# A change to a kernel

A Trainium2 kernel in Tile for eight cores. Each change is traced through the code before it is run; then its result is given, and at the end why.

## The inputs

From the reference program:

~~~python
kernel_name = 'mk_adaln_d1_jaxref_r8_604416'
~~~

The reference program's inputs, by name, type and shape, before any split over the cores:

~~~text
L0_attn_x: bfloat16 [32, 256, 128]
L0_attn_w_qkv: bfloat16 [384, 128]
L0_attn_b_qkv: bfloat16 [384]
L0_attn_w1_write: bfloat16 [64, 128]
L0_attn_w2_write: bfloat16 [64, 128]
L0_attn_w1_read: bfloat16 [64, 128]
L0_attn_w2_read: bfloat16 [64, 128]
L0_attn_w_out: bfloat16 [128, 128]
L0_attn_b_out: bfloat16 [128]
L0_attn_decay_logits: bfloat16 [16]
L0_attn_bias_scale: bfloat16 [16]
L0_ffn_Wg: bfloat16 [128, 8]
L0_ffn_W1: bfloat16 [8, 128, 256]
L0_ffn_W2: bfloat16 [8, 128, 256]
L0_ffn_W3: bfloat16 [8, 256, 128]
L0_c: bfloat16 [32, 128]
L0_wmod: bfloat16 [128, 768]
~~~

## The kernel

This version passes the check below.

~~~python
from concourse import mybir
import concourse.bass as bass
A = mybir.AluOpType
AF = mybir.ActivationFunctionType
AX = mybir.AxisListType
F = mybir.dt.float32
BF = mybir.dt.bfloat16
HF = mybir.dt.float16
SH = ("core_a", "core_b", "hbm")
def input_shard_spec():
    return {"L0_attn_x": (SH, None, None), "L0_c": (SH, None)}
def bcast(ap, axis, n):
    ap = ap.unsqueeze(axis)
    shape = list(ap.shape)
    shape[axis] = n
    return ap.to_broadcast(shape)
def kernel(tc, ins, outs):
    nc = tc.nc
    V, S, G, T = nc.vector, nc.scalar, nc.gpsimd, nc.tensor
    NB = 4
    x_d = ins["L0_attn_x"]
    out_v = outs[0].rearrange("(r b) (p n) d -> b p r (n d)", r=8, n=2)
    from contextlib import ExitStack
    with ExitStack() as es:
        cp = es.enter_context(tc.sbuf_pool(name="const", bufs=1))
        wk = es.enter_context(tc.sbuf_pool(name="work", bufs=2))
        big = es.enter_context(tc.sbuf_pool(name="big", bufs=3))
        dr = es.enter_context(tc.tile_pool(name="dram", bufs=1, space=bass.MemoryType.DRAM))
        ET = mybir.EngineType
        ms = es.enter_context(ExitStack())
        ms.enter_context(tc.manual_schedule(engines={ET.PE, ET.Activation, ET.DVE, ET.Pool, ET.SP}))
        x = cp.tile([128, NB, 2, 128], BF, name="x")
        def load_x(eng, b0, b1):
            eng.dma_start(out=x[:, b0:b1].rearrange("p b n d -> p b (n d)"), in_=x_d[b0:b1].rearrange("b (p n) d -> p b (n d)", n=2))
        c_sb = cp.tile([4, 128], BF, name="c_sb")
        wmod = cp.tile([128, 768], BF, name="wmod")
        wraw = cp.tile([128, 5, 128], BF, name="wraw")
        load_x(nc.sync, 0, 1)
        S.dma_start(out=c_sb[:], in_=ins["L0_c"][:, :])
        S.dma_start(out=wmod[:], in_=ins["L0_wmod"][:, :])
        S.preload_act_table_set("natural_log_exp_and_others")
        G.dma_start(out=wraw[:, 0:3, :], in_=ins["L0_attn_w_qkv"].rearrange("(s p) d -> p s d", p=128))
        for i, nm in enumerate(["w1_read", "w2_read", "w1_write", "w2_write"]):
            nc.sync.dma_start(out=wraw[64 * (i % 2):64 * (i % 2) + 64, 3 + i // 2, :], in_=ins["L0_attn_" + nm][:, :])
        bq = cp.tile([128, 384], BF, name="bq")
        V.memset(bq[:], 0.0)
        nc.sync.dma_start(out=bq[0:1, :], in_=ins["L0_attn_b_qkv"][:].unsqueeze(0))
        dl = cp.tile([128, 2, 16], BF, name="dl")
        nc.sync.dma_start(out=dl[:, 0, :], in_=ins["L0_attn_decay_logits"][:].partition_broadcast(128))
        nc.sync.dma_start(out=dl[:, 1, :], in_=ins["L0_attn_bias_scale"][:].partition_broadcast(128))
        load_x(nc.sync, 1, 4)
        woT = cp.tile([128, 128], BF, name="woT")
        nc.sync.dma_start_transpose(woT[:].unsqueeze(1), ins["L0_attn_w_out"][:, :])
        bout = cp.tile([1, 128], BF, name="bout")
        wg = cp.tile([128, 8], BF, name="wg")
        w1 = cp.tile([128, 8, 256], BF, name="w1")
        w2 = cp.tile([128, 8, 256], BF, name="w2")
        w3 = cp.tile([128, 8, 2, 128], BF, name="w3")
        gbo = cp.tile([128, NB, 128], HF, name="gbo")
        tieb = cp.tile([128, 8], F, name="tieb")
        mhalf = cp.tile([128, 2], F, name="mhalf")
        euler = cp.tile([128, 2], F, name="euler")
        nc.sync.dma_start(out=bout[:], in_=ins["L0_attn_b_out"][:].unsqueeze(0))
        nc.sync.dma_start(out=wg[:], in_=ins["L0_ffn_Wg"][:, :])
        nc.sync.dma_start(out=w3[:].rearrange("p e k d -> p (e k) d"), in_=ins["L0_ffn_W3"].rearrange("e (k p) d -> p (e k) d", p=128))
        ident = cp.tile([128, 128], BF, name="ident")
        G.memset(ident[:].bitcast(F), 0.0)
        G.affine_select(ident[:], ident[:], pattern=[[1, 128]], compare_op=A.not_equal, fill=1.0, base=0, channel_multiplier=-1)
        epst = cp.tile([128, 1], F, name="epst")
        V.memset(epst[:], 1e-5)
        onesb = cp.tile([128, 1], BF, name="onesb")
        V.memset(onesb[:], 1.0)
        row0 = cp.tile([128, 128], HF, name="row0")
        V.memset(row0[:], 0.0)
        V.memset(row0[0:1, :], 1.0)
        hT = [cp.tile([128, 257], HF, name=f"hT{b}") for b in range(NB)]
        for b in range(NB):
            V.memset(hT[b][:, 0:1], 0.0)
        identh = cp.tile([128, 128], HF, name="identh")
        K2 = [cp.tile([128, 8, 128], BF, name=f"K2_{i}") for i in range(2)]
        x1 = [cp.tile([128, 2, 128], F, name=f"x1_{b}") for b in range(NB)]
        h2T = [cp.tile([128, 256], HF, name=f"h2T{b}") for b in range(NB)]
        hw = [cp.tile([128, 8, 256], BF, name=f"hw{b}") for b in range(NB)]
        ys = [cp.tile([128, 256], BF, name=f"ys{b}") for b in range(NB)]
        ev = [cp.tile([128, 8, 256], BF, name=f"ev{b}") for b in range(NB)]
        WB = [cp.tile([128, 8, 256], BF, name=f"wb{i}") for i in range(2)]
        gab = cp.tile([128, NB, 2, 128], F, name="gab")
        wo = cp.tile([128, NB, 128], HF, name="wo")
        mod = cp.tile([128, 6, 4], F, name="mod")
        wqkvT = cp.tile([128, 384], BF, name="wqkvT")
        wl = cp.tile([128, 2, 2, 6, 16], BF, name="wl")
        fac = cp.tile([128, 2, 2, 16], F, name="fac")
        wmf = cp.tile([128, 2, 128], F, name="wmf")
        scT = cp.tile([128, 4], F, name="scT")
        scb = cp.tile([128, 4], BF, name="scb")
        rcs = cp.tile([128, NB + 1, 32], F, name="rcs")
        oki = cp.tile([1, 1], mybir.dt.int32, name="oki")
        with tc.psum_pool(name="psU", bufs=1) as pu, tc.psum_pool(name="psA", bufs=1) as ps:
            def mt(shape, dt, name, tag="p"):
                return ps.tile(shape, dt, name=name, tag=tag, bufs={"p": 2, "z": 1}[tag])
            def stats(src, mv, n):
                st = wk.tile([128, n, 6], F, name="st", bufs=3)
                for i in range(n):
                    V.bn_stats(st[:, i, :], src[:, i, :])
                for i in range(n):
                    V.bn_aggr(mv[:, i, :], st[:, i, :])
            xn = [cp.tile([128, 2, 128], HF, name=f"xn{b}") for b in range(NB)]
            mv1 = cp.tile([128, NB, 2, 2], F, name="mv1")
            rs1 = cp.tile([128, NB, 2], F, name="rs1")
            nm1 = cp.tile([128, NB, 2], F, name="nm1")
            def norm1(b0, b1, E):
                for b in range(b0, b1):
                    stats(x[:, b], mv1[:, b], 2)
                rs, nm = rs1[:, b0:b1].rearrange("p b n -> p (b n)"), nm1[:, b0:b1].rearrange("p b n -> p (b n)")
                mv = mv1[:, b0:b1].rearrange("p b n s -> p (b n) s")
                if b0:
                    yield
                S.activation(rs, mv[:, :, 1], AF.Ln, bias=epst[:])
                S.activation(rs, rs, AF.Exp, scale=-0.5)
                yield
                V.scalar_tensor_tensor(nm, mv[:, :, 0], -1.0, rs, op0=A.mult, op1=A.mult)
                for b in range(b0, b1):
                    for n in range(2):
                        E.tensor_scalar(xn[b][:, n, :], x[:, b, n, :], rs1[:, b, n:n + 1], nm1[:, b, n:n + 1], op0=A.mult, op1=A.add)
                yield
            ctp = mt([128, 4], BF, "ctp")
            T.transpose(ctp[:], c_sb[:], ident[0:4, 0:4])
            ce = cp.tile([128, 4], F, name="ce")
            S.activation(ce[:], ctp[:], AF.Exp, scale=-1.0)
            n0 = norm1(0, 1, V)
            next(n0)
            V.tensor_scalar_add(ce[:], ce[:], 1.0)
            V.reciprocal(ce[:], ce[:])
            V.tensor_tensor(scb[:], ctp[:], ce[:], op=A.mult)
            V.tensor_tensor(scT[:], ctp[:], ce[:], op=A.mult)
            next(n0)
            mp = mt([128, 6, 4], F, "mp", "z")
            for j in (0, 1, 3, 4):
                T.matmul(mp[:, j, :], lhsT=wmod[:, j * 128:(j + 1) * 128], rhs=scb[:], start=True, stop=True)
            tl = mt([128, 2, 128], BF, "tl")
            for i in range(2):
                T.transpose(tl[:, i, :], wraw[:, 3 + i, :], ident[:])
            mpv = mp[:].rearrange("p (a j) b -> p a j b", a=2)
            mov = mod[:].rearrange("p (a j) b -> p a j b", a=2)
            V.tensor_copy(mov[:, :, 0, :], mpv[:, :, 0, :])
            V.tensor_scalar_add(mov[:, :, 1, :], mpv[:, :, 1, :], 1.0)
            for rw in range(2):
                src = tl[:, rw, :].rearrange("p (w h c) -> p w c h", w=2, c=4)
                for w in range(2):
                    (S.copy if rw else V.tensor_copy)(wl[:, rw, w, 0:4, :], src[:, w])
                    (S.copy if rw else V.tensor_copy)(wl[:, rw, w, 4:6, :], src[:, w, 1:3, :])
            def w_qkv():
                tp = mt([128, 3, 128], BF, "tp", "z")
                for i in range(3):
                    T.transpose(tp[:, i, :], wraw[:, i, :], ident[:])
                S.mul(wqkvT[:, 0:128], tp[:, 0, :], 8 ** -0.5)
                S.copy(wqkvT[:, 128:384], tp[:, 1:3, :].rearrange("p a b -> p (a b)"))
            qtok = [cp.tile([128, 2, 2112], BF, name=f"qtok{i}") for i in range(2)]
            ktok = [cp.tile([128, 2, 8, 128], BF, name=f"ktok{i}") for i in range(2)]
            vtok = [cp.tile([128, 2, 16, 9], HF, name=f"vtok{b}") for b in range(NB)]
            msk = cp.tile([128, 2, 64], BF, name="msk")
            pos = cp.tile([128, 2], F, name="pos")
            G.iota(pos[:], pattern=[[128, 2]], base=-128, channel_multiplier=1, allow_small_or_imprecise_dtypes=True)
            def zero_tok(i):
                for kb in range(2):
                    G.memset(qtok[i][:, kb, 0:2048].rearrange("p (h x) -> p h x", x=128)[:, :, 0:64].bitcast(F), 0.0)
                    G.memset(ktok[i][:, kb, :, 0:64].bitcast(F), 0.0)
            def mask_tok(i, E, kbs=(0, 1)):
                cpy = S.copy if E is S else E.tensor_copy
                for kb in kbs:
                    cpy(qtok[i][:, kb, 0:2048].rearrange("p (h x) -> p h x", x=128)[:, :, 64:128], bcast(msk[:, 0], 1, 16))
                    cpy(ktok[i][:, kb, :, 64:128], bcast(msk[:, 1], 1, 8))
            G.memset(msk[:], 0.0)
            G.memset(msk[:, 1, 0:31], 1.0)
            G.affine_select(msk[:, 0, 0:31], msk[:, 0, 0:31], pattern=[[-4, 31]], compare_op=A.is_ge, fill=-1e36, base=-4, channel_multiplier=1)
            G.affine_select(msk[:, 1, 0:31], msk[:, 1, 0:31], pattern=[[-4, 31]], compare_op=A.is_ge, fill=0.0, base=-4, channel_multiplier=1)
            for j in range(4):
                G.affine_select(msk[:, 0, 31:63], msk[:, 0, 31:63], pattern=[[-4, 32]], compare_op=A.not_equal, fill=2.0 ** (-34 * (j - 2)), base=-j, channel_multiplier=1)
                G.affine_select(msk[:, 1, 31:63], msk[:, 1, 31:63], pattern=[[-4, 32]], compare_op=A.not_equal, fill=-2.0 ** (17 + 34 * (j - 2)), base=-j, channel_multiplier=1)
            zero_tok(0)
            for b in range(NB):
                G.memset(vtok[b][:, :, :, 8:9], 1.0)
            for i in range(2):
                G.memset(K2[i][64:128].rearrange("p i x -> p (i x)").bitcast(F), 0.0)
            lnd = cp.tile([128, 16], F, name="lnd")
            lnc = cp.tile([128, 16], F, name="lnc")
            arg = cp.tile([128, 2, 2, 16], F, name="arg")
            def decay():
                V.tensor_scalar_max(lnd[:], dl[:, 0, :], -40.0)
                S.activation(lnd[:], lnd[:], AF.Exp, scale=-1.0)
                S.activation(lnd[:], lnd[:], AF.Ln, bias=1.0)
                yield
                V.tensor_scalar_min(lnc[:], lnd[:], 0.51)
                yield
                for kb in range(2):
                    G.tensor_scalar(arg[:, kb, 0, :], lnc[:], pos[:, kb:kb + 1], -1.0, op0=A.mult, op1=A.mult)
                    G.tensor_scalar(arg[:, kb, 1, :], lnc[:], pos[:, kb:kb + 1], 1.0, op0=A.mult, op1=A.mult)
                S.activation(fac[:], arg[:], AF.Exp)
                yield
                V.tensor_tensor(fac[:, :, 0, :], fac[:, :, 0, :], bcast(dl[:, 1, :], 1, 2), op=A.mult)
                yield
            def guard_decay():
                G.tensor_scalar(rcs[:, NB, 0:16], lnd[:], 1e20 / 0.51, 1e-20, op0=A.mult, op1=A.add)
                G.tensor_copy(rcs[:, NB, 16:32], rcs[:, NB, 0:16])
            def late_setup():
                V.tensor_copy(identh[:], ident[:])
                G.memset(mhalf[:], -0.5)
                G.memset(euler[:], 2.718281828459045)
                G.iota(tieb[:], pattern=[[1, 8]], base=0, channel_multiplier=0, allow_small_or_imprecise_dtypes=True)
                G.tensor_scalar(tieb[:], tieb[:], -1e-6, 0.0, op0=A.mult, op1=A.add)
                G.memset(gbo[:].bitcast(F), 0.0)
                S.copy(wmf[:], wmod[:].rearrange("p (a j d) -> p a j d", a=2, j=3)[:, :, 2])
                yield
                gp = mt([4, 2, 128], F, "gp", "z")
                for i in range(2):
                    T.matmul(gp[:, i, :], lhsT=scT[:], rhs=wmf[:, i], start=True, stop=True)
                yield
                gm = cp.tile([4, 2, 128], F, name="gm")
                gs = cp.tile([4, 2, 128], F, name="gs")
                gv = cp.tile([4, 2, 128], F, name="gv")
                V.tensor_scalar(gs[:], gp[:], 0.0, 2.0, op0=A.is_ge, op1=A.mult)
                S.copy(gv[:], gp[:])
                V.scalar_tensor_tensor(gm[:], gv[:], -1.0, gv[:], op0=A.mult, op1=A.max)
                V.tensor_scalar_max(gm[:], gm[:], 0.25)
                V.scalar_tensor_tensor(gm[:], gs[:], -1.0, gm[:], op0=A.add, op1=A.mult)
                yield
                gd = dr.tile([4, 256], F, name="gd")
                G.dma_start(out=gd[:], in_=gm[:].rearrange("b a d -> b (a d)"))
                for _ in range(2):
                    yield
                G.dma_start(out=gab[:].rearrange("p b a d -> p (b a d)"), in_=gd[:].rearrange("b x -> (b x)").partition_broadcast(128))
                for _ in range(3):
                    yield
                G.tensor_tensor(gbo[0:1], gab[0:1, :, 0, :], bcast(bout[:], 1, NB), op=A.mult)
                V.tensor_tensor(wo[:], gab[:, :, 0, :], bcast(woT[:], 1, NB), op=A.mult)
                yield
            res = {}
            def q_(v, o):
                return v[..., o:o + 8]
            def proj(b, kb, P, qkv, tag):
                cur = hT[b][:, 1 + 128 * kb:129 + 128 * kb]
                prv = hT[b][:, 128 * kb:128 + 128 * kb]
                pb = mt([128, 2, 6, 2, 16], F, "pb", tag)
                pbv = pb[:].rearrange("p w c r h -> p (w c) r h")
                T.matmul(pbv[:, :, 0, :], lhsT=cur, rhs=wl[:, 0].rearrange("p w c h -> p (w c h)"), start=True, stop=True)
                T.matmul(pbv[:, 6:12, 1, :], lhsT=cur, rhs=wl[:, 1, 1].rearrange("p c h -> p (c h)"), start=True, stop=True)
                T.matmul(pbv[:, 0:6, 1, :], lhsT=prv, rhs=wl[:, 1, 0].rearrange("p c h -> p (c h)"), start=True, stop=True)
                S.copy(P[:].rearrange("p w c k r h -> p (w c) k (r h)")[:, :, kb, :], pbv.rearrange("p w r h -> p w (r h)"))
                pa = mt([128, 384], F, "pa", tag)
                T.matmul(pa[:], lhsT=cur, rhs=wqkvT[:], start=True, stop=False)
                T.matmul(pa[:], lhsT=row0[:], rhs=bq[:], start=False, stop=True)
                if kb == 0:
                    V.tensor_copy(qkv[:, kb, :], pa[:])
                else:
                    S.copy(qkv[:, kb, :], pa[:])
            def phase_p(b):
                E = V
                xp = mt([128, 256], F, "xp")
                xpv = xp[:].rearrange("p (q n) -> p n q", n=2)
                for n in range(2):
                    T.matmul(xpv[:, n, :], lhsT=xn[b][:, n, :], rhs=ident[:], start=True, stop=True)
                if b == 0:
                    w_qkv()
                yield
                V.tensor_scalar(hT[b][:, 1:257], xp[:], mod[:, 1, b:b + 1], mod[:, 0, b:b + 1], op0=A.mult, op1=A.add)
                if b == 0:
                    V.tensor_scalar_mul(bq[0:1, 0:128], bq[0:1, 0:128], 8 ** -0.5)
                yield
                q, k, v = qtok[b % 2], ktok[b % 2], vtok[b]
                P = wk.tile([128, 2, 6, 2, 2, 16], BF, name="P")
                qkv = wk.tile([128, 2, 384], F, name="qkv")
                qv = q[:].rearrange("p k (w y) -> p k w y", w=2)[:, :, :, 0:1024].rearrange("p k w (i x) -> p k w i x", x=128)
                kv = k[:, :, :, 0:64].rearrange("p k i (w x) -> p k w i x", w=2)
                q5 = qkv[:, :, 0:128].rearrange("p k (w i e) -> p k w i e", w=2, e=8)
                k5 = qkv[:, :, 128:256].rearrange("p k (w i e) -> p k w i e", w=2, e=8)
                def split(kb, what="hl"):
                    cpy = S.copy if b == 0 and kb == 1 else G.tensor_copy
                    if "h" in what:
                        for w in range(2):
                            cpy(qv[:, kb, w, :, 0:16].rearrange("p i (r e) -> p i r e", r=2), bcast(q5[:, kb, w], 2, 2))
                            cpy(kv[:, kb, w].rearrange("p i (r e) -> p i r e", r=4)[:, :, 0:3:2, :], bcast(k5[:, kb, w], 2, 2))
                    if "l" not in what:
                        return
                    G.tensor_tensor(q_(qv[:, kb], 16), q5[:, kb], q_(qv[:, kb], 0), op=A.subtract)
                    G.tensor_tensor(q_(kv[:, kb], 8), k5[:, kb], q_(kv[:, kb], 0), op=A.subtract)
                for kb in range(2):
                    proj(b, kb, P, qkv, "p")
                    yield
                p1 = P[:, 0].rearrange("p c k r h -> p c (k r h)")
                p2 = P[:, 1].rearrange("p c k r h -> p c (k r h)")
                L = wk.tile([128, 6, 64], BF, name="L")
                Y = wk.tile([128, 6, 64], BF, name="Y")
                split(0)
                V.tensor_tensor(Y[:, 0:3], p1[:, 1:4], bcast(p2[:, 0], 1, 3), op=A.mult)
                V.tensor_tensor(Y[:, 3:6], p1[:, 3:6], p2[:, 2:5], op=A.mult)
                V.tensor_tensor(L[:, 0:3], bcast(p1[:, 0], 1, 3), p2[:, 1:4], op=A.mult)
                V.tensor_tensor(L[:, 3:6], p1[:, 2:5], p2[:, 3:6], op=A.mult)
                yield
                V.tensor_tensor(L[:], L[:], Y[:], op=A.subtract)
                V.tensor_tensor(Y[:], L[:], L[:], op=A.mult)
                split(1, "hl" if b else "h")
                yield
                if b == 0:
                    split(1, "l")
                ss = wk.tile([128, 64], F, name="ss")
                V.tensor_reduce(ss[:], Y[:].rearrange("p c m -> p m c"), axis=AX.X, op=A.add)
                V.tensor_scalar_max(ss[:], ss[:], 1e-24)
                yield
                S.activation(ss[:], ss[:], AF.Ln)
                S.activation(ss[:], ss[:], AF.Exp, scale=-0.5)
                qk = wk.tile([128, 2, 16, 8], F, name="qk")
                qf = qkv[:, :, 0:128].rearrange("p k (h e) -> p k h e", e=8)
                kf = qkv[:, :, 128:256].rearrange("p k (h e) -> p k h e", e=8)
                V.tensor_tensor(qk[:], qf, kf, op=A.mult)
                yield
                g = wk.tile([128, 2, 2, 16], F, name="g")
                V.tensor_tensor(g[:].rearrange("p k r h -> p (k r h)"), ss[:], fac[:].rearrange("p k r h -> p (k r h)"), op=A.mult)
                Lv = L[:].rearrange("p c (k r w i) -> p k r w i c", k=2, r=2, w=2)
                gv_ = g[:].rearrange("p k r (w i) -> p k r w i", w=2)
                Q = wk.tile([128, 2, 16, 128], BF, name="Q", bufs=3)
                K = wk.tile([128, 2, 8, 128], BF, name="K", bufs=3)
                vd = wk.tile([128, 32, 9], BF, name="vd")
                res[b] = (Q, K, vd)
                for kb in range(2):
                    V.tensor_tensor(kv[:, kb, :, :, 24:27], Lv[:, kb, 1, :, :, 3:6], bcast(gv_[:, kb, 1], 3, 3), op=A.mult)
                    V.tensor_tensor(kv[:, kb, :, :, 27:30], Lv[:, kb, 1, :, :, 0:3], bcast(gv_[:, kb, 1], 3, 3), op=A.mult)
                    V.tensor_tensor(qv[:, kb, :, :, 24:30], Lv[:, kb, 0], bcast(gv_[:, kb, 0], 3, 6), op=A.mult)
                nc.sync.dma_start_transpose(K[:, 0], k[:, 0].rearrange("p i x -> p (i x)"))
                nc.sync.dma_start_transpose(Q[:, 0, 0:8], q[:, 0, 0:1024])
                nc.sync.dma_start_transpose(Q[:, 0, 8:16], q[:, 0, 1024:2048])
                nc.sync.dma_start_transpose(Q[:, 1], q[:, 1, 0:2048])
                nc.sync.dma_start_transpose(K[:, 1], k[:, 1].rearrange("p i x -> p (i x)"))
                yield
                pd = wk.tile([128, 32], F, name="pd")
                V.tensor_reduce(pd[:], qk[:].rearrange("p k h e -> p (k h) e"), axis=AX.X, op=A.add)
                V.tensor_scalar(pd[:], pd[:], -80.0, 80.0, op0=A.max, op1=A.min)
                V.tensor_copy(v[:, :, :, 0:8], qkv[:, :, 256:384].rearrange("p k (h e) -> p k h e", e=8))
                yield
                S.activation(pd[:], pd[:], AF.Exp)
                yield
                G.tensor_tensor(vd[:], v[:].rearrange("p k h e -> p (k h) e"), bcast(pd[:], 2, 9), op=A.mult)
                yield
                V.tensor_copy(K2[b % 2][0:64], K[0:64, 0])
                yield
            TY = ((0, 0), (0, 1), (1, 1))
            su, pt = {}, {}
            def a_su(s):
                b, ty, h0 = s // 6, s % 6 // 2, 8 * (s % 2)
                Q, K, vd = res[b]
                kb, qb = TY[ty]
                ks = K2[b % 2] if ty == 1 else K[:, kb]
                u = su[s] = pu.tile([128, 8, 128], F, name="su", offset=4096 * (s % 2))
                for m in range(8):
                    T.matmul(u[:, m, :], lhsT=ks[:, m, :], rhs=Q[:, qb, h0 + m, :], start=m % 4 == 0, stop=m % 4 == 3, skip_group_check=True)
            def a_exp(s):
                p = pt[s] = big.tile([128, 8, 128], BF, name="pt", bufs=4)
                S.activation(p[:].rearrange("p m q -> p (m q)"), su.pop(s)[:].rearrange("p m q -> p (m q)"), AF.Exp)
            def a_pv(s):
                b, ty, h0 = s // 6, s % 6 // 2, 8 * (s % 2)
                kb, qb = TY[ty]
                if s % 6 == 0:
                    vd = res[b][2]
                    op = res[b, "op"] = ps.tile([128, 2, 16, 9], F, name="op", tag="op", bufs=1)
                    T.matmul(op[:].rearrange("p k h e -> p (k h e)"), lhsT=ident[:], rhs=vd[:].rearrange("p m e -> p (m e)"), start=True, stop=False, skip_group_check=True)
                op, p = res[b, "op"], pt.pop(s)
                for m in range(8):
                    T.matmul(op[:, qb, h0 + m, :], lhsT=p[:, m, :], rhs=vtok[b][:, kb, h0 + m, :], start=False, stop=s % 6 == 5 and m == 7, skip_group_check=True)
            def phase_z(b):
                op = res[b, "op"]
                om = op[:].rearrange("p k h e -> p (k h) e")
                rc = rcs[:, b]
                V.reciprocal(rc, om[:, :, 8])
                o = wk.tile([128, 2, 128], HF, name="o")
                V.tensor_tensor(o[:].rearrange("p k (h e) -> p (k h) e", e=8), om[:, :, 0:8], bcast(rc, 2, 8), op=A.mult)
                yield
                to = mt([128, 2, 128], HF, "to", "z")
                for kb in range(2):
                    T.transpose(to[:, kb, :], o[:, kb, :], identh[:])
                oT = wk.tile([128, 256], HF, name="oT")
                V.tensor_copy(oT[:], to[:].rearrange("p k t -> p (k t)"))
                yield
                wp = mt([128, 2, 128], F, "wp", "z")
                for n in range(2):
                    T.matmul(wp[:, n, :], lhsT=row0[:], rhs=gbo[:, b, :], start=True, stop=False)
                    T.matmul(wp[:, n, :], lhsT=oT[:].rearrange("p (q n) -> p n q", n=2)[:, n, :], rhs=wo[:, b, :], start=False, stop=True)
                V.tensor_tensor(x1[b][:], wp[:], x[:, b], op=A.add)
                mv = wk.tile([128, 2, 2], F, name="mv")
                rs = wk.tile([128, 2], F, name="rs")
                nm = wk.tile([128, 2], F, name="nm")
                stats(x1[b], mv, 2)
                yield
                if b < NB - 1:
                    S.activation(rs[:], mv[:, :, 1], AF.Ln, bias=epst[:])
                    S.activation(rs[:], rs[:], AF.Exp, scale=-0.5)
                else:
                    G.tensor_scalar(rs[:], mv[:, :, 1], 1.0, 1e-5, op0=A.mult, op1=A.add)
                    G.tensor_tensor(rs[:], rs[:], mhalf[:], op=A.pow)
                V.scalar_tensor_tensor(nm[:], mv[:, :, 0], -1.0, rs[:], op0=A.mult, op1=A.mult)
                xn2 = wk.tile([128, 2, 128], HF, name="xn2")
                for n in range(2):
                    V.tensor_scalar(xn2[:, n, :], x1[b][:, n, :], rs[:, n:n + 1], nm[:, n:n + 1], op0=A.mult, op1=A.add)
                yield
                th = mt([128, 2, 128], HF, "th", "z")
                for n in range(2):
                    T.transpose(th[:, n, :], xn2[:, n, :], identh[:])
                V.tensor_scalar(h2T[b][:], th[:].rearrange("p n t -> p (n t)"), mod[:, 4, b:b + 1], mod[:, 3, b:b + 1], op0=A.mult, op1=A.add)
                yield
                lp = mt([128, 2, 8], F, "lp", "z")
                for n in range(2):
                    T.matmul(lp[:, n, :], lhsT=h2T[b][:, 128 * n:128 * n + 128], rhs=wg[:], start=True, stop=True)
                lg = wk.tile([128, 2, 8], F, name="lg")
                V.tensor_tensor(lg[:], lp[:], bcast(tieb[:], 1, 2), op=A.add)
                mx = wk.tile([128, 2, 8], F, name="mx")
                for n in range(2):
                    V.max(mx[:, n, :], lg[:, n, :])
                ed = wk.tile([128, 2], F, name="ed")
                V.tensor_tensor(ed[:], mx[:, :, 1], mx[:, :, 0], op=A.subtract)
                yield
                if b < NB - 1:
                    S.activation(ed[:], ed[:], AF.Exp)
                else:
                    G.tensor_tensor(ed[:], euler[:], ed[:], op=A.pow)
                k1 = wk.tile([128, 2, 8], F, name="k1")
                k2 = wk.tile([128, 2, 8], F, name="k2")
                V.tensor_tensor(k2[:], lg[:], mx[:, :, 1:2].to_broadcast([128, 2, 8]), op=A.is_ge)
                V.tensor_tensor(k1[:], lg[:], mx[:, :, 0:1].to_broadcast([128, 2, 8]), op=A.is_ge)
                wt = wk.tile([128, 3, 2], F, name="wt")
                V.tensor_scalar_add(wt[:, 0], ed[:], 1.0)
                V.reciprocal(wt[:, 0], wt[:, 0])
                V.tensor_tensor(wt[:, 1], ed[:], wt[:, 0], op=A.mult)
                V.tensor_tensor(wt[:, 2], wt[:, 0], wt[:, 1], op=A.subtract)
                cw = wk.tile([128, 2, 8], BF, name="cw")
                V.tensor_tensor(k2[:], k2[:], bcast(wt[:, 1], 2, 8), op=A.mult)
                V.tensor_tensor(k1[:], k1[:], bcast(wt[:, 2], 2, 8), op=A.mult)
                V.tensor_tensor(cw[:], k1[:], k2[:], op=A.add)
                yield
                tcw = mt([8, 2, 128], BF, "tcw", "z")
                for n in range(2):
                    T.transpose(tcw[:, n, :], cw[:, n, :], ident[:])
                cwT = wk.tile([8, 256], BF, name="cwT")
                V.tensor_copy(cwT[:], tcw[:].rearrange("p n t -> p (n t)"))
                cd = dr.tile([8, 256], BF, name=f"cd{b}")
                nc.sync.dma_start(out=cd[:], in_=cwT[:])
                for _ in range(3):
                    yield
                wb = WB[b % 2]
                nc.sync.dma_start(out=wb[:].rearrange("p e t -> p (e t)"), in_=cd[:].rearrange("e t -> (e t)").partition_broadcast(128))
                res[b, "wb"] = wb
                if b < NB - 1:
                    for _ in range(4):
                        yield
                    scale_h(b)
                    yield
            def scale_h(b):
                G.tensor_tensor(hw[b][:], res[b, "wb"][:], bcast(h2T[b][:], 1, 8), op=A.mult)
            M, U = {}, {}
            H = [[cp.tile([128, 2, 256], BF, name=f"{nm}{i}") for nm in ("silu", "hh")] for i in range(3)]
            def m_uv(j):
                if j < 2:
                    U[j] = pu.tile([128, 2, 256], F, name="u", offset=4096 * j), pu.tile([128, 2, 256], F, name="v", offset=4096 * j + 2048)
                uv(j, *U[j % 2])
            def uv(j, u, v):
                b, e = j // 8, j % 8
                for m in range(2):
                    T.matmul(u[:, m, :], lhsT=w1[:, e, 128 * m:128 * m + 128], rhs=h2T[b][:], start=True, stop=True)
                for m in range(2):
                    T.matmul(v[:, m, :], lhsT=w2[:, e, 128 * m:128 * m + 128], rhs=hw[b][:, e, :], start=True, stop=True)
            def m_act(j):
                act(*U[j % 2], *H[j % 3])
            def act(u, v, sl, hh):
                S.activation(sl[:], u[:], AF.Silu)
                V.tensor_tensor(hh[:], sl[:], v[:], op=A.mult)
            def m_y(j):
                b, e = j // 8, j % 8
                if j == 0:
                    M["y", b] = mt([128, 2, 128], F, "yp")
                mm_y(j, M["y", b % 2], H[j % 3][1])
            def mm_y(j, yp, hh):
                e = j % 8
                for m in range(2):
                    for n in range(2):
                        T.matmul(yp[:, n, :], lhsT=hh[:, m, 128 * n:128 * n + 128], rhs=w3[:, e, m, :], start=(e == 0 and n == 0 and m == 0), stop=(e == 7 and m == 1), skip_group_check=True)
            def m_out(b):
                yt = wk.tile([128, 2, 128], F, name="yt")
                V.tensor_tensor(yt[:], M["y", b % 2][:], bcast(gab[:, b, 1, :], 1, 2), op=A.mult)
                (V if b == NB - 1 else G).tensor_tensor(ys[b][:].rearrange("p (n d) -> p n d", n=2), yt[:], x1[b][:], op=A.add)
            def m_slot(j, last):
                if j + 1 <= last:
                    m_uv(j + 1)
                if j >= 1:
                    m_y(j - 1)
                if j <= last:
                    m_act(j)
                if j % 8 == 0 and j:
                    m_out(j // 8 - 1)
            def fallback():
                with tc.sbuf_pool(name="fb", bufs=1) as fp:
                    dm = fp.tile([128, 256], F, name="dm")
                    past = fp.tile([128, 256], F, name="past")
                    neg = fp.tile([128, 256], F, name="neg")
                    G.iota(dm[:], pattern=[[-1, 256]], base=128, channel_multiplier=1, allow_small_or_imprecise_dtypes=True)
                    V.tensor_scalar(past[:], dm[:], 0.0, None, op0=A.is_gt)
                    V.tensor_scalar(neg[:], dm[:], 0.0, -1e30, op0=A.is_lt, op1=A.mult)
                    V.tensor_scalar_max(dm[:], dm[:], 0.0)
                    lf = fp.tile([128, 16], F, name="lf")
                    la = fp.tile([128, 16], F, name="la")
                    V.tensor_scalar_mul(lf[:], dl[:, 0, :], -1.0)
                    V.tensor_tensor(la[:], lf[:], dl[:, 0, :], op=A.max)
                    S.activation(la[:], la[:], AF.Exp, scale=-1.0)
                    S.activation(la[:], la[:], AF.Ln, bias=1.0)
                    V.scalar_tensor_tensor(lf[:], lf[:], 0.0, la[:], op0=A.max, op1=A.add)
                    zr = fp.tile([128, 288], BF, name="zr")
                    G.memset(zr[:], 0.0)
                    for i in range(2):
                        G.memset(qtok[i][:], 0.0)
                    G.memset(ktok[0][:], 0.0)
                    k = ktok[0]
                    qs, ql = [t_[:].rearrange("p k (w y) -> p k w y", w=2)[:, :, :, 0:1024].rearrange("p k w (i x) -> p k w i x", x=128) for t_ in qtok]
                    kv = k[:, :, :, 0:64].rearrange("p k i (w x) -> p k w i x", w=2)
                    for b in range(NB):
                        fb_attn(b, fp, dm, past, neg, lf, zr, qs, ql, kv)
                        for _ in phase_z(b):
                            pass
                    scale_h(NB - 1)
                    for j in range(8):
                        uv(j, *U[1])
                        act(*U[1], *H[j % 3])
                        if j < 7:
                            mm_y(j, M["y", 0], H[j % 3][1])
                    uv(8, *U[0])
            def fb_attn(b, fp, dm, past, neg, lf, zr, qs, ql, kv):
                P = wk.tile([128, 2, 6, 2, 2, 16], BF, name="P")
                qkv = wk.tile([128, 2, 384], F, name="qkv")
                q5 = qkv[:, :, 0:128].rearrange("p k (w i e) -> p k w i e", w=2, e=8)
                k5 = qkv[:, :, 128:256].rearrange("p k (w i e) -> p k w i e", w=2, e=8)
                for kb in range(2):
                    proj(b, kb, P, qkv, "z")
                    for r in range(2):
                        V.tensor_copy(q_(qs[:, kb], 8 * r), q5[:, kb])
                        V.tensor_copy(q_(kv[:, kb], 16 * r), k5[:, kb])
                    V.tensor_tensor(q_(qs[:, kb], 16), q5[:, kb], q_(qs[:, kb], 0), op=A.subtract)
                    V.tensor_tensor(q_(kv[:, kb], 8), k5[:, kb], q_(kv[:, kb], 0), op=A.subtract)
                p1 = P[:, 0].rearrange("p c k r h -> p c (k r h)")
                p2 = P[:, 1].rearrange("p c k r h -> p c (k r h)")
                L = wk.tile([128, 6, 64], BF, name="L")
                Y = wk.tile([128, 6, 64], BF, name="Y")
                V.tensor_tensor(Y[:, 0:3], p1[:, 1:4], bcast(p2[:, 0], 1, 3), op=A.mult)
                V.tensor_tensor(Y[:, 3:6], p1[:, 3:6], p2[:, 2:5], op=A.mult)
                V.tensor_tensor(L[:, 0:3], bcast(p1[:, 0], 1, 3), p2[:, 1:4], op=A.mult)
                V.tensor_tensor(L[:, 3:6], p1[:, 2:5], p2[:, 3:6], op=A.mult)
                V.tensor_tensor(L[:], L[:], Y[:], op=A.subtract)
                V.tensor_tensor(Y[:], L[:], L[:], op=A.mult)
                ss = wk.tile([128, 64], F, name="ss")
                V.tensor_reduce(ss[:], Y[:].rearrange("p c m -> p m c"), axis=AX.X, op=A.add)
                V.tensor_scalar_max(ss[:], ss[:], 1e-24)
                S.activation(ss[:], ss[:], AF.Ln)
                S.activation(ss[:], ss[:], AF.Exp, scale=-0.5)
                g4 = ss[:].rearrange("p (k r h) -> p k r h", k=2, r=2)
                V.tensor_tensor(g4[:, :, 0, :], g4[:, :, 0, :], bcast(dl[:, 1, :], 1, 2), op=A.mult)
                Lv = L[:].rearrange("p c (k r w i) -> p k r w i c", k=2, r=2, w=2)
                gv_ = g4.rearrange("p k r (w i) -> p k r w i", w=2)
                for kb in range(2):
                    V.tensor_tensor(kv[:, kb, :, :, 24:27], Lv[:, kb, 1, :, :, 3:6], bcast(gv_[:, kb, 1], 3, 3), op=A.mult)
                    V.tensor_tensor(kv[:, kb, :, :, 27:30], Lv[:, kb, 1, :, :, 0:3], bcast(gv_[:, kb, 1], 3, 3), op=A.mult)
                    V.tensor_tensor(ql[:, kb, :, :, 24:30], Lv[:, kb, 0], bcast(gv_[:, kb, 0], 3, 6), op=A.mult)
                QS = wk.tile([128, 2, 16, 128], BF, name="Q", bufs=3)
                QL = wk.tile([128, 2, 16, 128], BF, name="Q", bufs=3)
                K = wk.tile([128, 2, 8, 128], BF, name="K", bufs=3)
                for kb in range(2):
                    for dst, t_, w in ((K, ktok[0][:, kb].rearrange("p i x -> p (i x)"), 0), (QS, qtok[0][:, kb], 0), (QS, qtok[0][:, kb], 1), (QL, qtok[1][:, kb], 0), (QL, qtok[1][:, kb], 1)):
                        tz = mt([128, 8, 128], BF, "tz", "z")
                        for i in range(8):
                            T.transpose(tz[:, i, :], t_[:, 1024 * w + 128 * i:1024 * w + 128 * i + 128], ident[:])
                        V.tensor_copy(dst[:, kb, 8 * w:8 * w + 8, :], tz[:])
                op = res[b, "op"] = ps.tile([128, 2, 16, 9], F, name="op", tag="op", bufs=1)
                T.matmul(op[:].rearrange("p k h e -> p (k h e)"), lhsT=ident[:], rhs=zr[:], start=True, stop=False, skip_group_check=True)
                for qb in range(2):
                    j0 = 128 - 128 * qb
                    for h0 in range(0, 16, 2):
                        sd, si = U[1]
                        for m in range(2):
                            for kb in range(qb + 1):
                                j = j0 + 128 * kb
                                T.matmul(sd[:, m, j:j + 128], lhsT=QS[:, qb, h0 + m, :], rhs=K[:, kb, (h0 + m) % 8, :], start=True, stop=True)
                                T.matmul(si[:, m, j:j + 128], lhsT=QL[:, qb, h0 + m, :], rhs=K[:, kb, (h0 + m) % 8, :], start=True, stop=True)
                        W = fp.tile([128, 2, 256], F, name="W")
                        lt = fp.tile([128, 2, 256], F, name="lt")
                        pr = fp.tile([128, 2, 256], BF, name="pr")
                        mx = fp.tile([128, 2], F, name="mxf")
                        n = 256 - j0
                        for m in range(2):
                            V.tensor_scalar(W[:, m, j0:], dm[:, j0:], lf[:, h0 + m:h0 + m + 1], None, op0=A.mult)
                        S.activation(W[:, :, j0:], W[:, :, j0:], AF.Exp, scale=-1.0)
                        V.tensor_tensor(W[:, :, j0:], W[:, :, j0:], bcast(past[:, j0:], 1, 2), op=A.mult)
                        V.tensor_tensor(lt[:, :, j0:], W[:, :, j0:], si[:, :, j0:], op=A.mult)
                        V.tensor_tensor(lt[:, :, j0:], lt[:, :, j0:], sd[:, :, j0:], op=A.add)
                        V.tensor_tensor(lt[:, :, j0:], lt[:, :, j0:], bcast(neg[:, j0:], 1, 2), op=A.add)
                        V.tensor_reduce(mx[:], lt[:, :, j0:], axis=AX.X, op=A.max)
                        V.tensor_tensor(lt[:, :, j0:], lt[:, :, j0:], bcast(mx[:], 2, n), op=A.subtract)
                        S.activation(pr[:, :, j0:], lt[:, :, j0:], AF.Exp)
                        tz = mt([128, 2, 2, 128], BF, "tz", "z")
                        pT = fp.tile([128, 2, 2, 128], BF, name="pT")
                        for m in range(2):
                            for kb in range(qb + 1):
                                T.transpose(tz[:, m, kb, :], pr[:, m, j0 + 128 * kb:j0 + 128 * kb + 128], ident[:])
                        V.tensor_copy(pT[:, :, 0:qb + 1, :], tz[:, :, 0:qb + 1, :])
                        for m in range(2):
                            for kb in range(qb + 1):
                                T.matmul(op[:, qb, h0 + m, :], lhsT=pT[:, m, kb, :], rhs=vtok[b][:, kb, h0 + m, :], start=False, stop=qb == 1 and h0 == 14 and m == 1 and kb == 1, skip_group_check=True)
            bg = []
            def advance(g_):
                if next(g_, 0) == 0:
                    bg.remove(g_)
            def step():
                for g_ in list(bg):
                    advance(g_)
            ET = mybir.EngineType
            start = {0: [phase_p(2)], 1: [norm1(3, 4, G)], 4: [phase_p(3)], 6: [phase_z(0)], 12: [phase_z(1)], 18: [phase_z(2)], 24: [phase_z(3)]}
            p0, p1 = phase_p(0), phase_p(1)
            dec, n1, n2 = decay(), norm1(1, 2, G), norm1(2, 3, G)
            ls = late_setup()
            zero_tok(1)
            def run(*items):
                for g_ in items:
                    if isinstance(g_, tuple):
                        g_[0](*g_[1:])
                    else:
                        next(g_)
            run(p0, p0, (mask_tok, 0, V), p0, p0, dec, n1, p0, p0, n1, dec, dec, p0, n1, p0, dec, p1, p0, (mask_tok, 1, S, (0,)), p1, p0, p1, p0, p0, n2, ls,
                (mask_tok, 1, S, (1,)), p1, n2, p1, (a_su, 0), n2, p1, ls)
            pre = {0: (p0, p1), 1: (p1, ls)}
            bg += [p1, ls]
            for t in range(25):
                if t < 23:
                    a_su(t + 1)
                if t >= 1:
                    a_pv(t - 1)
                if t < 24:
                    a_exp(t)
                bg[0:0] = start.get(t, [])
                if t in pre:
                    run(*pre[t])
                for g_ in list(bg):
                    if t not in pre or g_ not in (p1, ls):
                        advance(g_)
                if t == 9:
                    guard_decay()
                if t == 12:
                    nc.sync.dma_start(out=w1[:], in_=ins["L0_ffn_W1"].rearrange("e d h -> d e h"))
                    nc.sync.dma_start(out=w2[:], in_=ins["L0_ffn_W2"].rearrange("e d h -> d e h"))
            def guard_count():
                yield
                yield
                cl = wk.tile([128, NB + 1, 32], F, name="cl", bufs=1)
                okt = wk.tile([128, NB + 1, 32], BF, name="okt", bufs=1)
                V.tensor_scalar(cl[:], rcs[:], 1e-34, 1e20, op0=A.max, op1=A.min)
                V.tensor_tensor(okt[:], cl[:], rcs[:], op=A.is_equal)
                yield
                cnt = ps.tile([1, (NB + 1) * 32], F, name="cnt", tag="op", bufs=1)
                T.matmul(cnt[:], lhsT=onesb[:], rhs=okt[:].rearrange("p b h -> p (b h)"), start=True, stop=True)
                cs = wk.tile([1, 1], F, name="cs")
                V.tensor_reduce(cs[:], cnt[:], axis=AX.X, op=A.add)
                V.tensor_scalar(oki[:], cs[:], -1.0, float(128 * (NB + 1) * 32), op0=A.mult, op1=A.add)
                yield
            bg.append(guard_count())
            m_uv(0)
            M["y", 1] = mt([128, 2, 128], F, "yp")
            for j in range(8):
                m_slot(j, 8)
                step()
            while bg:
                step()
            bad = nc.values_load(oki[:], min_val=0, max_val=128 * (NB + 1) * 32)
            ms.close()
            with tc.collective(replica_groups=[list(range(8))], shared_outs=[e[:] for e in ev], sems=NB) as cc:
                def send(b):
                    cc.remote_dma_broadcast_einops(ev[b][:], ys[b][:], remote_sem=cc.sems[b], repeat="R p f -> S p R f")
                def rest(redo):
                    if redo:
                        fallback()
                    for j in range(8, 33):
                        m_slot(j, 31)
                        if j % 8 == 0:
                            send(j // 8 - 1)
                        if j == 8 and not redo:
                            scale_h(NB - 1)
                at_if = dict(M)
                with tc.If(bad != 0, preferred_fallthrough_block=False) as cmp:
                    with tc.manual_schedule(engines={ET.PE, ET.Activation, ET.DVE}):
                        rest(True)
                M.clear()
                M.update(at_if)
                with cmp.Else():
                    with tc.manual_schedule(engines={ET.PE, ET.Activation, ET.DVE}):
                        rest(False)
                for b in range(NB):
                    cc.wait_inc(cc.sems[b], 16, acquire=[ev[b][:]])
                    nc.sync.dma_start(out=out_v[b], in_=ev[b][:])
~~~

## The check

Each version is built for the chip and then run in the instruction-level simulator with its race detector on. The run must end, and the outputs must be finite and agree with the reference within bounds. A version can fail by a data race, a semaphore race, a deadlock, NaN or inf, wrong values, a read of memory that it has not written, or a refusal by the build. The simulator fills memory that was never written with NaN and refuses most reads of bytes that still belong to an earlier tile. Tile gives a tile its slot at its first write; tiles of one tag take their slots in the order in which the code first writes them, while other ready work may be reordered; a deadlock over slots is found when the kernel is built.

## Change 1, to the kernel above

~~~diff
--- before.py
+++ after.py
@@ -615,7 +615,7 @@
                 for g_ in list(bg):
                     advance(g_)
             ET = mybir.EngineType
-            start = {0: [phase_p(2)], 1: [norm1(3, 4, G)], 4: [phase_p(3)], 6: [phase_z(0)], 12: [phase_z(1)], 18: [phase_z(2)], 24: [phase_z(3)]}
+            start = {0: [phase_p(2)], 2: [norm1(3, 4, G)], 4: [phase_p(3)], 6: [phase_z(0)], 12: [phase_z(1)], 18: [phase_z(2)], 24: [phase_z(3)]}
             p0, p1 = phase_p(0), phase_p(1)
             dec, n1, n2 = decay(), norm1(1, 2, G), norm1(2, 3, G)
             ls = late_setup()
@@ -628,7 +628,7 @@
                         next(g_)
             run(p0, p0, (mask_tok, 0, V), p0, p0, dec, n1, p0, p0, n1, dec, dec, p0, n1, p0, dec, p1, p0, (mask_tok, 1, S, (0,)), p1, p0, p1, p0, p0, n2, ls,
                 (mask_tok, 1, S, (1,)), p1, n2, p1, (a_su, 0), n2, p1, ls)
-            pre = {0: (p0, p1), 1: (p1, ls)}
+            pre = {0: (p0, p1, p1), 1: (p1, ls)}
             bg += [p1, ls]
             for t in range(25):
                 if t < 23:
~~~

### Trace

1. Hunk one moves the key of `norm1(3, 4, G)` in `start` from 1 to 2, so three steps shift by one trip: bn_stats on `x[:, 3]`, Ln/Exp on `rs1[:, 3]`, and the writes of `xn[3]` (SBUF, [128, 2, 128] fp16). Hunk two makes `pre[0]` `(p0, p1, p1)`, so `phase_p(1)` takes one more step in trip 0. This touches `qk`, `ss`, `g`, `qtok[1]`, `ktok[1]`, `Q`, `K`, `pd` and `K2[1]`. No pool, shape or semaphore argument changes.

2. Hunk two first, by counting `p1`. The `run(...)` list holds `p1` six times, so `phase_p(1)` stands after its sixth yield, past `split(1, "hl" if b else "h")`. Step 7 writes `ss`, step 8 takes Ln/Exp of `ss` and writes `qk`, step 9 uses `fac` and starts the transposes, steps 10 to 12 make `pd` and `vd`, and step 13 writes `K2[1]`. Before the change step 7 fell in trip 0 and step 8 in trip 1. Now 7 and 8 fall in trip 0, 9 in trip 1, 10 in trip 2 and 13 in trip 5.

3. Does step 9 find `fac` ready? `dec` appears four times in `run`, and its fourth step holds `V.tensor_tensor(fac[:, :, 0, :], ...)`, which ends before the loop. Step 8 reads `ss` and `qkv`, written by steps 7, 3 and 4. The first consumer of batch 1 is `a_su(6)`, issued at t=5 through `a_su(t + 1)`, using `res[1]`, set at step 9 in trip 1. `K2[1]` is first read by `a_su(8)` at t=7, after step 13 at t=5. These reads are all preceded by their writes.

4. Could the extra step upset rotating tags? `phase_p(2)` starts at t=0 and reaches `P`, `qkv` in trip 2, `ss` in trip 6 and `Q` in trip 8. `phase_p(1)` is always ahead of it, and moves further ahead. The first-write order per tag remains 0, 1, 2, 3. `p0` stands at 12 steps after `run`, and `pre[0]` still brings its thirteenth, `K2[0]`, before `a_su(2)` at t=1.

5. Now hunk one. For `b0=3`, `if b0: yield` is taken, so `norm1` has three working steps: stats; `S.activation(rs, ...)` twice; then `V.scalar_tensor_tensor(nm, ...)` with `E.tensor_scalar(xn[b][:, n, :], ...)`. `advance` calls `next` once per trip. Its yields give None, which is not 0, so the generator stays in `bg`.

6. Old trips: started at 1, it was not excluded there, since only `p1` and `ls` are. Stats ran at t=1, activations at t=2, `xn[3]` at t=3. `phase_p(3)` entered at t=4 and read `xn[3]` in its first step, one trip after the write.

7. New trips: stats at t=2, activations at t=3, `xn[3]` at t=4. Which of the two runs first in trip 4? `bg[0:0] = start.get(t, [])` inserts at the front. At t=2 it gives [norm1(3), phase_p(2), p1, ls]; at t=4 it gives [phase_p(3), norm1(3), phase_p(2), ...]. The loop `for g_ in list(bg): advance(g_)` therefore advances `phase_p(3)` first.

8. The first step of `phase_p(3)` issues `T.matmul(xpv[:, n, :], lhsT=xn[b][:, n, :], rhs=ident[:], ...)` with b=3, for n=0 and 1. Has anything written `xn[3]` by then? It is allocated by `cp.tile`, with no memset, and the only writer is the `tensor_scalar` of `norm1(3, 4, G)`, coming later in the same trip. Program order gives a write after the read, so a dependency tracker makes the Pool write wait for the matmul, not the reverse. `manual_schedule` includes PE and Pool, and no printed line reverses the two.

9. The consequence is certain: both matmuls load 128x128 fp16 bytes of `xn[3]` that no instruction has written. NaN through `xp` and `hT[3]` would follow only if the read were let through. The remaining users of the shifted data, `mv1`, `rs1` and `nm1` at batch 3, keep their order inside `norm1`.

10. Weighing: hunk two closes. Hunk one puts the read of `xn[3]` ahead of its sole write on every schedule, so the expected first failure is a read of never-written memory; NaN downstream would be secondary, and a builder refusal over the unwritten tile is a lesser possibility.

Verdict before the run: it reads memory that it has not written, or goes out of bounds (chance of passing: 3 in 100).

### Result

The version read memory that it had not written, or went out of bounds.

~~~text
concourse.bass_interp.WorkerFailure: Worker process crashed during simulation: 1 (exit code 1), 2 (exit code 1), 3 (exit code 1), 4 (exit code 1), 5 (exit code 1), 6 (exit code 1), 7 (exit code 1), 8 (exit code 1)
Worker 1 raised RuntimeError: Attempt to read data for sbuf tensor xn3_206 (id: 69) accessed memory that's uninitialized
(The other workers' errors are in this exception's `raised`, and on stderr.)
~~~

## Trying a fix

Step 8 found this fault: `xn3_206` in the message is `xn[3]`, read at t=4 by the first step of `phase_p(3)` before its only write. A repair must put that step behind `norm1(3, 4, G)`; starting `phase_p(3)` at 5 does so and keeps both hunks.

~~~diff
--- before.py
+++ after.py
@@ -616,5 +616,5 @@
                     advance(g_)
             ET = mybir.EngineType
-            start = {0: [phase_p(2)], 2: [norm1(3, 4, G)], 4: [phase_p(3)], 6: [phase_z(0)], 12: [phase_z(1)], 18: [phase_z(2)], 24: [phase_z(3)]}
+            start = {0: [phase_p(2)], 2: [norm1(3, 4, G)], 5: [phase_p(3)], 6: [phase_z(0)], 12: [phase_z(1)], 18: [phase_z(2)], 24: [phase_z(3)]}
             p0, p1 = phase_p(0), phase_p(1)
             dec, n1, n2 = decay(), norm1(1, 2, G), norm1(2, 3, G)
~~~

`xn[3]` is written at t=4 and read at t=5. `phase_p(3)` now sets `res[3]` in step 9 at t=13, before `a_su(18)` at t=17; `vd` comes at t=16, before `a_pv(18)` at t=19; `K2[1]` comes at t=17, before `a_su(20)` at t=19. Tags keep their batch order. The new risk is that the transposes of batch 3 now follow the `w1` and `w2` loads on the SP queue, which closes no cycle of waits. Chance of passing: 93 in 100.

The patched version passed the check.

The run confirms that starting `phase_p(3)` at 5 cures the fault, with both hunks kept; the patched version was not run on a chip. It gives up one trip of lead: all thirteen steps of `phase_p(3)` come a trip later, and step 9 now leads `a_su(18)` by four trips instead of five. Advancing `norm1(3, 4, G)` before `phase_p(3)` in trip 4 would also order the write first. No run tested hunk two alone.

## Why change 1 failed

The deciding rule is from the code: the issue order of the generators fixes which access comes first, and where the read comes first, a tracked dependency can only hold the later write behind it. In the original kernel `norm1(3, 4, G)` wrote `xn[3]` at t=3, one trip ahead of its reader, so the front insertion did no harm. A chip would be harmed too (not run): by the code, batch 3's projections would be built from leftover SBUF bytes.

The trace in hindsight. The forecast was right. Steps 7 and 8 decided it and hold: the front insertion advances `phase_p(3)` ahead of the last step of `norm1(3, 4, G)` in trip 4. The recounts agree: six `p1` and twelve `p0` entries in `run`, and step 13 of `phase_p(1)` in trip 5. The result settles step 10's doubt between a refused read, NaN and a build refusal: the simulation had started, and it stopped at the read. The patched version passed with the extra `p1` step in it, which agrees with steps 2 to 4.

To carry over. When a generator's start trip is moved in a hand-scheduled loop, recount the trip in which it writes each shared tile. The write has to be issued before the first read of the tile. If both fall in one trip, check which of the two the list advances first, since insertion at the front puts the newcomer ahead of the generators already there, in that trip and in later ones.
